# A change to a kernel

A Trainium2 kernel in raw Bass. Each change is traced through the code before it is run; then its result is given, and at the end why.

## The inputs

The reference program's inputs, by name, type and shape:

~~~text
x: float32 [32, 128, 2048]
itok_B_1_7: int32 [32]
itok_B_1_14: int32 [32]
L0_cond_weight: float32 [2048, 2048]
L0_cond_bias: float32 [2048]
L0_cond_lora_a_weights: float32 [8, 16, 2048]
L0_cond_lora_b_weights: float32 [8, 2048, 16]
L0_cond_scaling_factors: float32 [8]
L1_cond_weight: float32 [16, 2048, 2048]
~~~

## The kernel

This version passes the check below. Parts that the changes do not touch are left out, as marked.

~~~python
from contextlib import ExitStack
import concourse.bass as bass
from concourse import mybir
F32 = mybir.dt.float32
F32R = mybir.dt.float32r
I32 = mybir.dt.int32
ALU = mybir.AluOpType
P = 128
NB = 32
T = 16
HT = 8
G = 4
NG = 2
NQ = 8
NA = 8
RANK = 16
NW = 16
C1 = 4
PART = (1, 0, 3, 2)
NU = 8
K = 7
NRAW = 8
NS = 6
NOST = 4
IDS = 5 * NB + 3
STEP = 2048.0
WARM = 12
MM = 0.2267
STEP_US = 48 * MM
LEAD = 13.0
X_ROLE = {"b11": (0, 0), "b12": (0, 1), "b21": (1, 0), "b22": (1, 1)}
W_ROLE = {"a11": (0, 0), "a12": (0, 1), "a21": (1, 0), "a22": (1, 1)}
X_PLAIN = (("x", 0, 0), ("x", 1, 0), ("x", 0, 0), ("t", 0), ("x", 1, 1), ("x", 1, 1), ("t", 1))
X_ADDED = {2: (0, 1), 3: (1, 1), 4: (0, 1), 6: (1, 0)}
X_SAVED = {2: 0, 3: 1}
W_PLAIN = (("w", 0, 0), ("w", 0, 1), ("s", 0), ("s", 1), ("s", 2), ("s", 3), ("w", 1, 1))
UNIT = (1, 0, -1, 0, 1, 0, 1)
SLOT = ({"X": 0, "Y": 1, "Q": 2, "Z": 1}, {"X": 2, "Y": 1, "Q": 0, "Z": 1})
TARGET = ("X", "Y", "Q", "X", "X", "Z", "X")
HOME = {"Y": (0, 0), "Z": (0, 1), "X": (1, 0), "Q": (1, 1)}
MADE_OF = ((1, 0), (1, 1), (0, 0), (0, 1))
MADE_AS = (2, 0, 1, 3)
MADE_FROM = 10.0
MADE_EVERY = 18.0
class Eight:
    t = ("b11", "b21", "b11", "b21", "b12", "b22", "b12", "b22")
    w = ("a11", "a12", "a21", "a22", "a11", "a12", "a21", "a22")
# ... lines 48 to 55 left out
    w_need = ("a11", "a12", "a21", "a22")
    w_done = (("a11", 4), ("a12", 5), ("a21", 6), ("a22", 7))
class Seven:
# ... lines 59 to 65 left out
    last = {0: 1, 1: 5, 3: 4, 2: 6}
    x_need = ("b11", "b12", "b22", "b21")
    x_done = (("b11", 3), ("b12", 4), ("b22", 5), ("b21", 6))
    w_need = ("a21", "a22", "a11", "a12")
    w_done = (("a21", 3), ("a11", 4), ("a12", 5), ("a22", 6))
PLAIN = (0, 1)
FORM = [Eight if q in PLAIN else Seven for q in range(NG * K)]
STEPS = [(q, i) for q in range(NG * K) for i in range(len(FORM[q].t))]
NSTEP = len(STEPS)
BEGIN = [STEPS.index((q, 0)) for q in range(NG * K)]
MADE = [(role, h) for role in FORM[2].w_need for h in range(2)]
def last_step(q, blk):
    return BEGIN[q] + FORM[q].last[blk]
def evicts(s):
    q, i = STEPS[s]
    return FORM[q].blk[i] is not None
# ... lines 82 to 88 left out
        before = [u for u in range(s) if sets[u] == side]
# ... lines 90 to 105 left out
SETS, X_SLOT, X_STEP, PRIOR_EV, PRIOR_X = place_steps()
def place_tiles(needs, dones):
    slots, freed = [dict(zip(needs[0], range(4)))], [{}]
    for q in range(1, NG * K):
        was = dones[q - 1]
        slots.append({role: slots[-1][old] for role, (old, _) in zip(needs[q], was)})
        freed.append({role: (old, BEGIN[q - 1] + i) for role, (old, i) in zip(needs[q], was)})
    return slots, freed
XS, X_FREED = place_tiles([f.x_need for f in FORM], [f.x_done for f in FORM])
WS, W_FREED = place_tiles([f.w_need for f in FORM], [f.w_done for f in FORM])
# ... lines 116 to 143 left out
def cost_of(b):
    if b[0] == "S":
        return (12 if b[4] == 0 else 6) * MM
    return {"W": 12 * MM, "LA": 2.1, "LB": 0.24}[b[0]]
def program(nc, xt, x1, a0, w0, w1, bt, bias, ids, scal, eye, out):
    blocks = plan_blocks()
    at = {b: n for n, b in enumerate(blocks)}
# ... lines 151 to 155 left out
    end1 = te[at["W", NSTEP - 1, 3]]
    def t_of(s):
        if s < 0:
            return s * STEP_US
        return ts[at["W", s, 0]] if s < NSTEP else end1 + (s - NSTEP) * STEP_US
    def ev_key(s, ot):
        return te[at["W", s, ot if s == NSTEP - 1 else 3]] + 0.4 + 0.1 * ot
    def made_key(p):
        return MADE_FROM + MADE_EVERY * p
    def s_slot(b):
        return (3 * b[3] + b[4]) % NS
    def yadd_key(q, ot):
        key = te[at["LB", q, ot]] + 0.3
        if q == 0 and ot >= HT:
            key = max(key, end1 + (7.4 if ot < 12 else 17.0) + 0.2 * ot)
        return key
    def first_free(n):
        if n < 4:
            return max(s for s in range(NSTEP) if X_SLOT[s] == n // 2)
        return max(w for w in range(2 * NSTEP) if w % 3 == n - 4) // 2
    splits = []
    for s, (q, i) in enumerate(STEPS):
        for h in range(2):
            key = t_of(s) + (24 * h - 48) * MM + (3.2 if FORM[q] is Seven and (i, h) == (4, 0) else 0.25)
            splits.append((key - (6.0 if s == 0 else 0.0), "W", (s, h)))
        if X_STEP[s] == s:
            for c in range(2):
                splits.append((t_of(s - 1) + 0.2 + 1.6 * c - (6.0 if s == 0 else 0.0), "T", (s, c)))
    weights = [b for b in blocks if b[0] == "S"]
    for n, b in enumerate(weights):
        if n >= NS:
# ... lines 187 to 191 left out
        key = end1 + 0.2 + 1.5 * (n - 2) if 2 <= n < NS else free + 0.2
# ... lines 193 to 215 left out
    splits.sort(key=lambda t: (t[0], t[1], t[2]))
    number = {(kind, *index): n for n, (_, kind, index) in enumerate(splits)}
    split_key = {(kind, *index): key for key, kind, index in splits}
    def lo_key(*what):
        return split_key[what] + 1.2
    loads = []
    for q in range(NG * K):
        n = q % K
        for role in X_ROLE:
            for c in range(2):
                if q == 0:
                    key = -30.0 + {"b11": 1.5, "b21": 6.0, "b12": 16.0, "b22": 18.0}[role] + 1.2 * c
                else:
                    key = lo_key("T", X_FREED[q][role][1], c) + 1.5
                loads.append((key, "x", (q, role, c)))
                if n in X_SAVED:
                    loads.append((key + 22.0, "xsave", (q, role, c)))
        for role in W_ROLE:
            for h in range(2):
                if q == 0:
                    key = -30.0 + {"a11": 1.0, "a12": 4.0, "a21": 10.0, "a22": 13.0}[role] + 1.2 * h
                else:
                    key = lo_key("W", W_FREED[q][role][1], h) + 1.5
                loads.append((key, "w", (q, role, h)))
    for p in range(8):
        for i in range(4):
            loads.append((made_key(p) - 12.0 + 0.1 * i, "made", (p, i)))
        for i, after in ((1, 3.0), (0, 6.0), (2, 9.0), (3, 12.0)):
            loads.append((made_key(p) + after, "keep", (p, i)))
    tile_no = [None] * NRAW
    free_at = []
    for role in ("a21", "a11", "a12", "a22"):
# ... lines 248 to 254 left out
    for key, kind, index in splits:
        if kind not in ("S", "BS"):
            continue
        what = (kind, *index)
# ... lines 259 to 261 left out
        raw_fill[what] = fills[k]
        loads.append((free_at[k], "raw", what))
        raw_user[k], free_at[k] = what, key + 1.5
    adds, sums = [], []
    for q in range(NG * K):
        n, s0 = q % K, BEGIN[q]
        for role in ("a11", "a22"):
            for h in range(2):
                if UNIT[n]:
                    if q == 0:
                        key = {"a11": -28.0, "a22": 0.0}[role] + 4.0 * h
                    else:
                        key = lo_key("W", W_FREED[q][role][1], h) + 11.0
                    adds.append((key, "unit", (q, role, h)))
        if n in X_ADDED:
            for role in X_ROLE:
                for c in range(2):
                    adds.append((lo_key("T", X_FREED[q][role][1], c) + 10.5, "acc", (q, role, c)))
        if FORM[q] is Eight:
            continue
        for h in range(2):
            adds.append((t_of(s0 - 2 + h) + 0.3, "s1", (q, h)))
            adds.append((t_of(s0 + h) + 0.3, "s2", (q, h)))
            adds.append((t_of(s0 + 2) + 0.3 + 2.5 * h, "s4", (q, h)))
            adds.append((t_of(s0 + 3) + 0.3 + 2.5 * h, "s3", (q, h)))
        for c in range(2):
            sums.append((t_of(s0 - 1) + 6.0 + 0.1 * c, "t3", (q, c)))
            sums.append((t_of(s0 - 1) + 8.3 if c == 0 else t_of(s0) + 6.5, "t2", (q, c)))
            sums.append((t_of(s0) + 8.0 + 0.1 * c, "t4", (q, c)))
            sums.append((t_of(s0 + 1) + 8.0 + 0.1 * c, "t1", (q, c)))
# ... lines 292 to 299 left out
                for name, (q, i) in (("z", z_at[blk]), ("w", w_at[blk])):
                    sums.append((t_of(BEGIN[q] + i) + 8.3 + 0.1 * oh, name, (g, blk, oh)))
    for p in range(8):
        for i, kind in enumerate(("m1", "m2", "m3", "m4")):
            adds.append((made_key(p) + 3.0 * i, kind, (p,)))
    for key, kind, index in splits:
        if kind == "S" and index[2] // 2 == PART[index[1]]:
            adds.append((key - 1.0, "eye", index))
    adds.sort(key=lambda t: (t[0], t[1], t[2]))
    pool_no, count = {}, 0
    for _, kind, index in adds:
        if kind != "acc":
            count += 1
            pool_no[(kind, *index)] = count
    sums.sort()
# ... lines 315 to 324 left out
    def out_no(q, kc, b):
        return (q * C1 + kc) * G + b
# ... lines 327 to 366 left out
    loads.sort(key=lambda t: (t[0], t[1], t[2]))
    with ExitStack() as ctx:
        def sem(name):
            return ctx.enter_context(nc.semaphore(name))
        def sb(name, shape, dt=F32, where=ctx):
            return where.enter_context(nc.sbuf_tensor(name, shape, dt))
# ... lines 373 to 375 left out
        sorted_f = sb("sorted_f", [P, NB])
# ... lines 377 to 381 left out
            acc = sb("acc", [P, 3, 4, 2048], where=one)
            xb = sb("xb", [P, 4, 2, 1024], where=one)
            wb = sb("wb", [P, 4, 2, 1024], where=one)
            tx = sb("tx", [P, 2, 2, 2048], F32R, where=one)
# ... lines 386 to 397 left out
        wide = first[0:NB, 0:P]
# ... lines 399 to 407 left out
        below, put, ones = (first[0:NB, c:c + NB] for c in (812, 844, 876))
        rank, odd_i = first[0:NB, 908:909], first[0:NB, 912:912 + NB + 1].bitcast(I32)
        pick = acc[:, 1, 2, 0:NB * NA].rearrange("p (b a) -> p b a", a=NA)
        bank = [ctx.enter_context(nc.psum_tensor(f"acc{i}", [P, 512], F32)) for i in range(8)]
        acca = bank[7]
        s_ids = sem("s_ids")
        s_eye = sem("s_eye")
        s_const = sem("s_const")
# ... lines 416 to 418 left out
        s_put = sem("s_put")
        s_order = sem("s_order")
        s_mask = sem("s_mask")
        s_xb = [[sem(f"s_xb{i}_{c}") for c in range(2)] for i in range(4)]
        s_xa = [[sem(f"s_xa{i}_{c}") for c in range(2)] for i in range(4)]
        s_xv = [[sem(f"s_xv{i}_{c}") for c in range(2)] for i in range(4)]
        s_wb = [[sem(f"s_wb{i}_{c}") for c in range(2)] for i in range(4)]
        s_ml = [[sem(f"s_ml{i}_{c}") for c in range(4)] for i in range(2)]
        s_mv = [[sem(f"s_mv{i}_{c}") for c in range(4)] for i in range(2)]
        s_y0 = [[sem(f"s_y0_{i}_{c}") for c in range(4)] for i in range(3)]
        s_pool = sem("s_pool")
# ... lines 430 to 432 left out
        s_mm = sem("s_mm")
# ... lines 434 to 440 left out
        s_ya = sem("s_ya")
        s_ev1 = sem("s_ev1")
        s_out = [sem(f"s_out{i}") for i in range(NOST)]
        w_sums = nc.dram_tensor("w_sums", (4, 2, 2, 2, P, 1024), F32).ap()
        x_sums = nc.dram_tensor("x_sums", (NG, 2, 2, 2, 2, P, 1024), F32).ap()
        y0 = nc.dram_tensor("y0", (NB, 2, P, 1024), F32).ap()
        added_no, saved_no = {}, {}
        added, kept = [0] * 4, [0] * 4
        for q in range(NG * K):
            for role in X_ROLE:
                k = XS[q][role]
                if q % K in X_ADDED:
                    added[k] += 16
# ... lines 454 to 457 left out
        def x_tile(q, role, c):
            return xb[:, XS[q][role], c, :]
        def w_tile(q, role, h):
            return wb[:, WS[q][role], h, :]
        def x_ready(eng, q, role, c):
            if (q, role) in added_no:
                eng.wait_ge(s_xa[XS[q][role]][c], added_no[q, role])
            else:
                eng.wait_ge(s_xb[XS[q][role]][c], 16 * (q + 1))
        def x_saved(eng, q, role, c):
            if (q, role) in saved_no:
                eng.wait_ge(s_xv[XS[q][role]][c], saved_no[q, role])
        def w_loaded(eng, q, role, h):
            eng.wait_ge(s_wb[WS[q][role]][h], 16 * (q + 1))
        def w_ready(eng, q, role, h):
            if ("unit", q, role, h) in pool_no:
                eng.wait_ge(s_pool, pool_no["unit", q, role, h])
            else:
                w_loaded(eng, q, role, h)
        def ev_done(eng, s, ot):
            eng.wait_ge(s_copy if (s, ot) in by_copy else s_ev, ev_no[s, ot])
        def blk_view(slot, blk):
            return acc[:, slot, blk, :].rearrange("p (b m) -> p b m", b=G)
        def tile_view(slot, blk, ot):
            return blk_view(slot, blk)[:, :, P * ot:P * ot + P]
        def made_tile(p, i):
            c = (4 * (p % 2) + i) * 1024
            return acc[:, 2].rearrange("p k n -> p (k n)")[:, c:c + 1024]
        def made_loaded(eng, p, i):
            eng.wait_ge(s_ml[p % 2][i], 16 * (p // 2 + 1))
        def made_kept(eng, p, i):
            eng.wait_ge(s_mv[p % 2][i], 16 * (p // 2 + 1))
        def bank_at(s, ot):
            return bank[4 * SETS[s] + ot]
        def by_batch(t):
            return t[:].rearrange("p (b n) -> p b n", b=G)
        def lb_bank(q, ot):
            if ot < 8:
                return ot % 4
            return 4 + (ot % 4 if q else ot % 3)
        def la_bank(q):
            return bank[7] if q else bank[3]
        def acca_of(q, b):
            return la_bank(q)[32 * b:32 * b + 32, P * b:P * b + P]
        def s_bank(kc, b):
            return bank[4 * (kc % 2) + b]
        def x_half(q, kh, b):
            return ystage[:, 1, b, :] if (q, kh) == (0, 1) else xst[:, b, :]
        def load_order(eng, what, q):
            top = (NB, NW, NA, 2)[what]
            lo, hi = (G * q, G * q + G) if what < 3 else (q, q + 1)
            _, values = nc.values_load_multi_w_load_instructions(
                order_i[0:1, what, lo:hi], engines=[eng.engine], min_val=0, max_val=top - 1)
            return values
        def load_flags(eng, what, top):
            _, values = nc.values_load_multi_w_load_instructions(
                order_i[0:1, what, 0:NQ], engines=[eng.engine], min_val=0, max_val=top)
            return values
# ... lines 516 to 535 left out
        for n, (key, kind, index) in enumerate(splits):
            scalar_tasks.append((key, "hi", n, index))
            vector_tasks.append((key + 1.2, "lo", n, index))
        for key, s, ot in fast:
            scalar_tasks.append((key, "ev", 0, (s, ot)))
        for key, s, ot in slow:
            vector_tasks.append((key, "ev", 0, (s, ot)))
        for key, kind, index in sums:
# ... lines 544 to 554 left out
        scalar_tasks.sort(key=lambda t: (t[0], t[2], t[1], t[3]))
        vector_tasks.sort(key=lambda t: (t[0], t[2], t[1], t[3]))
        before_ev = {}
        for n, (_, what, _, index) in enumerate(vector_tasks):
# ... lines 559 to 568 left out
        def _(eng):
            registers = {}
            def order(what, q):
                if (what, q) not in registers:
                    registers.pop((what, q - 3), None)
                    registers[what, q] = load_order(eng, what, q)
                return registers[what, q]
            def load_x(q, role, c):
# ... lines 577 to 586 left out
                else:
# ... lines 588 to 590 left out
                    src = x_sums[g, i, k, j, c]
                eng.dma_start(x_tile(q, role, c), src).then_inc(s_xb[slot][c], 16)
            def save_x(q, role, c):
                k, j = X_ROLE[role]
                x_ready(eng, q, role, c)
                eng.dma_start(x_sums[q // K, X_SAVED[q % K], k, j, c], x_tile(q, role, c))\
                    .then_inc(s_xv[XS[q][role]][c], 16)
            def load_w(q, role, h):
                n = q % K
                if q:
                    eng.wait_ge(s_lo, number["W", W_FREED[q][role][1], h] + 1)
                o, k = W_ROLE[role]
                what = W_PLAIN[n]
                if what[0] == "w":
                    src = w0[2 * what[1] + o, 2 * what[2] + k, h]
                else:
                    if q < K:
                        made_kept(eng, MADE.index((role, h)), MADE_AS.index(what[1]))
                    src = w_sums[what[1], o, k, h]
                eng.dma_start(w_tile(q, role, h), src).then_inc(s_wb[WS[q][role]][h], 16)
            def load_made(p, i):
                role, h = MADE[p]
                o, k = W_ROLE[role]
                if p >= 2:
                    made_kept(eng, p - 2, i)
                    eng.wait_ge(s_pool, pool_no["m4", p - 2])
                big_o, big_k = MADE_OF[i]
                eng.dma_start(made_tile(p, i), w0[2 * big_o + o, 2 * big_k + k, h]).then_inc(s_ml[p % 2][i], 16)
            def keep_made(p, i):
                role, h = MADE[p]
                o, k = W_ROLE[role]
                eng.wait_ge(s_pool, pool_no[("m2", "m1", "m3", "m4")[i], p])
                eng.dma_start(w_sums[MADE_AS[i], o, k, h], made_tile(p, i)).then_inc(s_mv[p % 2][i], 16)
            def store_y0(g, name, blk):
                slot, (big_o, big_j) = SLOT[g][name], HOME[name]
                o, j = blk // 2, blk % 2
                if name == "Q":
                    for oh in range(2):
                        eng.wait_ge(s_sum, sum_no["w", g, blk, oh])
                else:
                    s = last_step(K * g + {"Y": 1, "Z": 5, "X": 6}[name], blk)
                    for ot in range(4):
                        ev_done(eng, s, ot)
                b0 = 16 * g + 4 * (2 * big_j + j)
                dst = y0[b0:b0 + G, big_o, :, 512 * o:512 * o + 512].rearrange("b p n -> p b n")
                eng.dma_start(dst, blk_view(slot, blk)).then_inc(s_y0[slot][blk], 16)
            def y0_stored(slot, blks=range(4)):
                for blk in blks:
                    eng.wait_ge(s_y0[slot][blk], 64 if slot == 1 else 32)
            def load_raw(what):
# ... lines 641 to 651 left out
                cond = {"cond": order(3, q)[0], "cond_hint": False} if j == 2 else {}
                eng.dma_start(raw[:, k, :], src, **cond).then_inc(s_raw[k], 16)
            eng.dma_start(ids_i, ids).then_inc(s_ids, 16)
            eng.dma_start(eye_s[:], eye).then_inc(s_eye, 16)
            ordered = False
            for key, kind, index in loads:
                if kind in ("raw", "la", "xs", "y") and not ordered:
                    ordered = True
                    eng.wait_ge(s_order, 4)
                if kind == "x":
                    if index[:2] != (0, "b11"):
# ... lines 663 to 684 left out
                elif kind == "xs":
# ... lines 686 to 692 left out
                    src = xt[bass.ds(order(0, q)[b], 1), kh].rearrange("a p n -> (a p) n")
                    eng.dma_start(x_half(q, kh, b), src).then_inc(s_xs[kh], 16)
                elif kind == "y":
                    q, half, part, b = index
# ... lines 697 to 702 left out
                    elif b == 0:
                        if part == 0:
                            eng.wait_ge(s_mm, at["LA", 0, 1] + 1)
                        y0_stored(2, (2 * part, 2 * part + 1))
                    done = s_ys[2 if part == 1 else half]
                    src = y0[bass.ds(order(0, q)[b], 1), half].rearrange("a p n -> (a p) n")
                    eng.dma_start(ystage[:, half, b, cols], src[:, cols]).then_inc(done, 16)
                elif kind == "out":
                    q, kc, b = index
# ... lines 712 to 722 left out
        def _(eng):
# ... lines 724 to 726 left out
            def beside(eng, s):
                if s in before_ev:
                    eng.wait_ge(*before_ev[s])
                eng.wait_ge(s_mm, at["W", s, 3] + 1)
            for key, kind, index in adds:
                if kind == "acc":
                    q, role, c = index
# ... lines 734 to 736 left out
                    eng.dma_start(x_tile(q, role, c), x1[q // K, 2 * big_k + k, 2 * big_j + j, c],
                                  accum_op=ALU.add).then_inc(s_xa[XS[q][role]][c], 16)
                    continue
                if kind == "unit":
                    q, role, h = index
                    w_loaded(eng, q, role, h)
                    v = w_tile(q, role, h).rearrange("p (s n) -> p s n", s=2)[:, :, 256 * h:256 * h + P]
                    ins = eng.tensor_tensor(v, v, eye_s[:], ALU.add if UNIT[q % K] > 0 else ALU.subtract)
                elif kind == "s1":
                    q, h = index
                    beside(eng, BEGIN[q] - 3 + h)
                    w_loaded(eng, q, "a21", h)
                    w_ready(eng, q, "a22", h)
                    a21, a22 = w_tile(q, "a21", h), w_tile(q, "a22", h)
                    ins = eng.tensor_tensor(a21, a21, a22, ALU.add)
                elif kind == "s2":
                    q, h = index
                    beside(eng, BEGIN[q] - 1 + h)
                    eng.wait_ge(s_lo, number["W", BEGIN[q], h] + 1)
                    eng.wait_ge(s_pool, pool_no["s1", q, h])
                    s1, a11 = w_tile(q, "a21", h), w_tile(q, "a11", h)
                    ins = eng.tensor_tensor(a11, s1, a11, ALU.subtract)
                elif kind == "s4":
                    q, h = index
                    beside(eng, BEGIN[q] + 1)
                    eng.wait_ge(s_lo, number["W", BEGIN[q] + 1, h] + 1)
                    eng.wait_ge(s_pool, pool_no["s2", q, h])
                    s2, a12 = w_tile(q, "a11", h), w_tile(q, "a12", h)
                    ins = eng.tensor_tensor(a12, a12, s2, ALU.subtract)
                elif kind == "s3":
                    q, h = index
                    beside(eng, BEGIN[q] + 2)
                    eng.wait_ge(s_lo, number["W", BEGIN[q] + 2, h] + 1)
                    eng.wait_ge(s_pool, pool_no["s4", q, h])
                    s2, a22 = w_tile(q, "a11", h), w_tile(q, "a22", h)
                    ins = eng.tensor_tensor(s2, a22, s2, ALU.subtract)
                elif kind in ("m1", "m2", "m3", "m4"):
                    p, = index
                    a21, a22, a11, a12 = (made_tile(p, i) for i in range(4))
                    if kind == "m1":
                        made_loaded(eng, p, 0)
                        made_loaded(eng, p, 1)
                        ins = eng.tensor_tensor(a22, a21, a22, ALU.subtract)
                    elif kind == "m2":
                        made_loaded(eng, p, 2)
                        eng.wait_ge(s_pool, pool_no["m1", p])
                        ins = eng.tensor_tensor(a21, a11, a21, ALU.add)
                    elif kind == "m3":
                        eng.wait_ge(s_pool, pool_no["m2", p])
                        ins = eng.tensor_tensor(a11, a11, a22, ALU.add)
                    else:
                        made_loaded(eng, p, 3)
                        eng.wait_ge(s_pool, pool_no["m3", p])
                        ins = eng.tensor_tensor(a12, a11, a12, ALU.subtract)
                else:
                    q, kc, u, j = index
                    what = ("S", q, kc, u, j)
                    eng.wait_ge(s_raw[raw_of[what]], raw_fill[what])
                    t, c = raw[:, raw_of[what], :], 2 * u % 4
                    for s2 in range(2):
                        v = t[:, 512 * s2 + P * (c + s2):512 * s2 + P * (c + s2) + P]
                        ins = eng.tensor_tensor(v, v, eye_s[:, 0], ALU.add)
                ins.then_inc(s_pool, 1)
        @block.scalar
        def _(eng):
            for c in range(2):
                eng.dma_start(x_tile(0, "b11", c), x1[0, 0, 0, c]).then_inc(s_xb[0][c], 16)
            eng.wait_ge(s_ones, 1)
            eng.copy(tiny[:, 1:2], tiny[:, 0:1])
            for key, what, n, index in scalar_tasks:
                if what == "ev1":
                    q, kc, b = index
                    if n >= NOST:
                        eng.wait_ge(s_out[n % NOST], 16 * (n // NOST))
                    eng.wait_ge(s_mm, at["S", q, kc, NU - 1, max(0, b - 1)] + 1)
                    eng.copy(ost[:, n % NOST, :], s_bank(kc, b)[:]).then_inc(s_ev1, 1)
                    continue
                if what == "ev":
# ... lines 815 to 819 left out
                        eng.wait_ge(s_y0[slot][blk], 16)
                    elif k == 2:
                        for p in (6, 7):
                            for i in range(4):
                                made_kept(eng, p, i)
                    eng.wait_ge(s_mm, at["W", s, ot] + 1)
                    eng.copy(tile_view(slot, blk, ot), by_batch(bank_at(s, ot))).then_inc(s_copy, 1)
                    continue
                kind = splits[n][1]
                if kind == "W":
# ... lines 830 to 833 left out
                    else:
                        eng.wait_ge(s_pool, pool_no[("s2", "s1", "s3", "s4")[i - 2], q, h])
                    tile = 2 * s + h - 3
                    if tile >= 0:
                        eng.wait_ge(s_mm, at["W", tile // 2, 2 * (tile % 2) + 1] + 1)
                elif kind == "T":
                    s, c = index
# ... lines 841 to 843 left out
                    else:
                        eng.wait_ge(s_sum, sum_no[{2: "t2", 3: "t1", 4: "t3", 6: "t4"}[i], q, c])
                    if PRIOR_X[s] is not None:
                        eng.wait_ge(s_mm, at["W", PRIOR_X[s], 3] + 1)
                elif kind == "Y":
                    q, half, b, part = index
                    last_ot = HT * half + (3 if part == 0 else 7)
                    eng.wait_ge(s_ya, T * q + last_ot + 1)
                    if q:
                        eng.wait_ge(s_mm, at["S", q - 1, C1 - 1, 7 if half else 3, 2] + 1)
                    elif half:
                        for blk in range(4):
# ... lines 856 to 873 left out
                else:
# ... lines 875 to 881 left out
                    if m >= 0:
                        eng.wait_ge(s_mm, at[weights[m + 1] if j == 1 else weights[m]] + 1)
                    else:
                        eng.wait_ge(s_mm, at["W", first_free(m + NS), 3] + 1)
                src, hi, _ = split_views(kind, index)
                eng.copy(hi, src).then_inc(s_hi, 1)
        @block.vector
        def _(eng):
# ... lines 890 to 894 left out
            eng.scalar_tensor_tensor(out=base, in0=row_f, scalar=float(NB), in1=index_row,
                                     op0=ALU.mult, op1=ALU.add).then_inc(s_key, 1)
            eng.wait_ge(s_count, 1)
            before, after = (acca[0:NB, c:c + NB + 1] for c in (0, NB + 1))
# ... lines 899 to 902 left out
            eng.scalar_tensor_tensor(out=pair, in0=odd_i, scalar=STEP, in1=after,
                                     op0=ALU.mult, op1=ALU.add).then_inc(s_key, 1)
            eng.wait_ge(s_key, 6)
            eng.scalar_tensor_tensor(out=key_t, in0=pair, scalar=STEP, in1=base,
                                     op0=ALU.min, op1=ALU.subtract).then_inc(s_key, 1)
            eng.wait_ge(s_key, 7)
            eng.tensor_scalar(below, key_t[:, 0:NB], key_t[:, NB:NB + 1], 0.0, ALU.is_gt, ALU.add, accum_out=rank)\
                .then_inc(s_key, 1)
            eng.wait_ge(s_key, 8)
            eng.tensor_scalar(put, places, rank[:, 0:1], None, ALU.is_equal).then_inc(s_key, 1)
            eng.tensor_copy(wide, id7_col.to_broadcast([NB, P])).then_inc(s_key, 1)
            for key, what, n, index in vector_tasks:
                if what == "order":
                    eng.wait_ge(s_put, 1)
                    eng.tensor_copy(order_i[:, 0:2, :].rearrange("p k b -> p (k b)"), acca[0:1, 128:128 + 2 * NB])\
                        .then_inc(s_order, 1)
                    eng.wait_ge(s_put, 2)
                    eng.tensor_copy(sorted_f[:], bank[6][:, 0:NB]).then_inc(s_order, 1)
                    eng.wait_ge(s_order, 2)
                    eng.tensor_copy(order_i[:, 2, :], sorted_f[0:1]).then_inc(s_order, 1)
                    quads = order_i[:, 1, :].rearrange("p (q b) -> p q b", b=G)
                    eng.tensor_tensor(order_i[:, 3, 0:NQ], quads[:, :, 2], quads[:, :, 3], ALU.not_equal)\
                        .then_inc(s_order, 1)
                    continue
                if what == "mask":
# ... lines 928 to 934 left out
                    eng.wait_ge(s_mask, 2)
                    eng.tensor_reduce(mask[:], pick, mybir.AxisListType.X, ALU.add).then_inc(s_mask, 1)
                    eng.wait_ge(s_mask, 3)
                    continue
                if what in ("t1", "t2", "t3", "t4"):
# ... lines 940 to 946 left out
                    elif what == "t2":
                        eng.wait_ge(s_lo, number["T", BEGIN[q], c] + 1)
                        eng.wait_ge(s_sum, sum_no["t3", q, c])
                        x_saved(eng, q, "b11", c)
                        ins = eng.tensor_tensor(b11, b11, b12, ALU.add)
                    elif what == "t4":
                        eng.wait_ge(s_lo, number["T", BEGIN[q] + 1, c] + 1)
                        eng.wait_ge(s_sum, sum_no["t2", q, c])
                        x_saved(eng, q, "b21", c)
                        ins = eng.tensor_tensor(b21, b21, b11, ALU.subtract)
# ... lines 957 to 1008 left out
                if what == "ev":
# ... lines 1010 to 1028 left out
                    else:
                        ev_done(eng, BEGIN[q] + {1: 0, 4: 3, 5: 2}[i], ot)
                    eng.wait_ge(s_mm, at["W", s, ot] + 1)
                    got = by_batch(bank_at(s, ot))
                    if k == 5 and opens:
# ... lines 1034 to 1043 left out
                if kind == "BS":
                    _, two = index[1:]
                    src = raw[0:2 * RANK, raw_of[(kind,) + index], :]
                    eng.tensor_tensor(bs[64:96, two, :], src, bs[0:32, two, :], ALU.subtract).then_inc(s_lo, 1)
                    continue
                src, hi, lo = split_views(kind, index)
                eng.tensor_tensor(lo, src, hi, ALU.subtract).then_inc(s_lo, 1)
        @block.tensor
        def _(eng):
# ... lines 1053 to 1058 left out
            ins.then_inc(s_count, 1)
            eng.wait_ge(s_hi, 1)
            for i in range(WARM):
                eng.matmul(bank[0][:], tx[:, 0, 0, 0:P], tx[:, 0, 0, 0:512], start=True, stop=True)
            for blk in blocks:
                if blk[0] == "W":
                    _, s, ot = blk
                    if blk == ("W", 0, 1):
                        eng.wait_ge(s_key, 9)
                        eng.matmul(acca[0:1, 128:128 + NB], index_col, put, start=True, stop=True)
                        eng.matmul(acca[0:1, 128 + NB:128 + 2 * NB], id14_col, put, start=True, stop=True)\
                            .then_inc(s_put, 1)
                        eng.wait_ge(s_key, 10)
                        eng.matmul(bank[6][:, 0:NB], wide, put, start=True, stop=True).then_inc(s_put, 1)
                    if blk == ("W", 1, 2):
                        eng.wait_ge(s_order, 2)
                    if blk == ("W", NSTEP - 8, 0):
                        eng.wait_ge(s_order, 4)
                        differ = load_flags(eng, 3, 1)
                    q, i = STEPS[s]
# ... lines 1079 to 1090 left out
                    for kt in range(4):
# ... lines 1092 to 1096 left out
                        ins = eng.matmul(dst, wl, xh, start=False, stop=(kt == 3), skip_group_check=True)
                    ins.then_inc(s_mm, 1)
                elif blk[0] == "LA":
                    _, q, kh = blk
# ... lines 1101 to 1181 left out
def kernel(x, itok_B_1_7, itok_B_1_14, L0_cond_weight, L0_cond_bias, L0_cond_lora_a_weights,
# ... lines 1183 to 1188 left out
    at = np.arange(NB)
# ... lines 1190 to 1198 left out
    arrays = {
# ... lines 1200 to 1207 left out
        "ids": c(np.hstack([np.tile(id14, (NB, 1)), id14[:, None], np.tile(at, (NB, 1)), at[:, None],
                            np.asarray(itok_B_1_7)[:, None], at[:, None] < at, STEP * (at[:, None] > at),
                            np.tile(places, (NB, 1))]).astype(np.int32)),
        "scal": c(np.broadcast_to(np.concatenate([np.asarray(L0_cond_scaling_factors), np.arange(NA)])
                                  .astype(np.float32), (P, 2 * NA))),
        "eye": np.tile(np.eye(P, dtype=np.float32), (1, 2)),
    }
    nc = bacc.Bacc("TRN2", target_bir_lowering=False, num_devices=1, dynamic_dma_scratch_size=1024)
    aps = {name: nc.dram_tensor(name, a.shape, mybir.dt.from_np(a.dtype), kind="ExternalInput").ap()
           for name, a in arrays.items()}
    o = nc.dram_tensor("out", (NB, P, T * P), F32, kind="ExternalOutput").ap()
# ... lines 1219 to 1222 left out
~~~

## The check

Each version is built for the chip and then run in the instruction-level simulator with its race detector on. The run must end, and the outputs must be finite and agree with the reference within bounds. A version can fail by a data race, a semaphore race, a deadlock, NaN or inf, wrong values, a read of memory that it has not written, or a refusal by the build. The simulator fills memory that was never written with NaN and refuses most reads of bytes that still belong to an earlier tile.

## Change 1, to the kernel above

~~~diff
--- before.py
+++ after.py
@@ -33,15 +33,16 @@
 X_PLAIN = (("x", 0, 0), ("x", 1, 0), ("x", 0, 0), ("t", 0), ("x", 1, 1), ("x", 1, 1), ("t", 1))
 X_ADDED = {2: (0, 1), 3: (1, 1), 4: (0, 1), 6: (1, 0)}
 X_SAVED = {2: 0, 3: 1}
-W_PLAIN = (("w", 0, 0), ("w", 0, 1), ("s", 0), ("s", 1), ("s", 2), ("s", 3), ("w", 1, 1))
+W_PLAIN = (("w", 0, 0), ("w", 0, 1), ("s", 0), ("s", 0), ("w", 0, 0), ("s", 0), ("w", 1, 1))
+W_ADDED = {3: ("w", 0, 0), 4: ("w", 1, 0), 5: ("s", 1)}
 UNIT = (1, 0, -1, 0, 1, 0, 1)
 SLOT = ({"X": 0, "Y": 1, "Q": 2, "Z": 1}, {"X": 2, "Y": 1, "Q": 0, "Z": 1})
 TARGET = ("X", "Y", "Q", "X", "X", "Z", "X")
 HOME = {"Y": (0, 0), "Z": (0, 1), "X": (1, 0), "Q": (1, 1)}
 MADE_OF = ((1, 0), (1, 1), (0, 0), (0, 1))
-MADE_AS = (2, 0, 1, 3)
+MADE_AS = {0: 0, 2: 1}
 MADE_FROM = 10.0
-MADE_EVERY = 18.0
+MADE_EVERY = 16.5
 class Eight:
     t = ("b11", "b21", "b11", "b21", "b12", "b22", "b12", "b22")
     w = ("a11", "a12", "a21", "a22", "a11", "a12", "a21", "a22")
@@ -66,9 +67,9 @@
     last = {0: 1, 1: 5, 3: 4, 2: 6}
     x_need = ("b11", "b12", "b22", "b21")
     x_done = (("b11", 3), ("b12", 4), ("b22", 5), ("b21", 6))
-    w_need = ("a21", "a22", "a11", "a12")
+    w_need = ("a11", "a21", "a22", "a12")
     w_done = (("a21", 3), ("a11", 4), ("a12", 5), ("a22", 6))
-PLAIN = (0, 1)
+PLAIN = (0,)
 FORM = [Eight if q in PLAIN else Seven for q in range(NG * K)]
 STEPS = [(q, i) for q in range(NG * K) for i in range(len(FORM[q].t))]
 NSTEP = len(STEPS)
@@ -173,14 +174,16 @@
         if n < 4:
             return max(s for s in range(NSTEP) if X_SLOT[s] == n // 2)
         return max(w for w in range(2 * NSTEP) if w % 3 == n - 4) // 2
+    def begins(s):
+        return -6.0 if s == 0 else 4.5 if s == 2 and FORM[0] is Seven else 0.0
     splits = []
     for s, (q, i) in enumerate(STEPS):
         for h in range(2):
             key = t_of(s) + (24 * h - 48) * MM + (3.2 if FORM[q] is Seven and (i, h) == (4, 0) else 0.25)
-            splits.append((key - (6.0 if s == 0 else 0.0), "W", (s, h)))
+            splits.append((key + begins(s), "W", (s, h)))
         if X_STEP[s] == s:
             for c in range(2):
-                splits.append((t_of(s - 1) + 0.2 + 1.6 * c - (6.0 if s == 0 else 0.0), "T", (s, c)))
+                splits.append((t_of(s - 1) + 0.2 + 1.6 * c + begins(s), "T", (s, c)))
     weights = [b for b in blocks if b[0] == "S"]
     for n, b in enumerate(weights):
         if n >= NS:
@@ -224,7 +227,10 @@
         for role in X_ROLE:
             for c in range(2):
                 if q == 0:
-                    key = -30.0 + {"b11": 1.5, "b21": 6.0, "b12": 16.0, "b22": 18.0}[role] + 1.2 * c
+                    at_first = {"b11": 1.5, "b21": 6.0, "b12": 16.0, "b22": 18.0}
+                    if FORM[0] is Seven:
+                        at_first = {"b11": 1.5, "b21": 6.0, "b12": 14.0, "b22": 12.0}
+                    key = -30.0 + at_first[role] + 1.2 * c
                 else:
                     key = lo_key("T", X_FREED[q][role][1], c) + 1.5
                 loads.append((key, "x", (q, role, c)))
@@ -233,15 +239,17 @@
         for role in W_ROLE:
             for h in range(2):
                 if q == 0:
-                    key = -30.0 + {"a11": 1.0, "a12": 4.0, "a21": 10.0, "a22": 13.0}[role] + 1.2 * h
+                    key = -30.0 + {"a11": 1.0, "a12": 4.0, "a21": 10.0, "a22": 11.0}[role] + 1.2 * h
+                    if FORM[0] is Eight and role == "a22":
+                        key += 2.0
                 else:
                     key = lo_key("W", W_FREED[q][role][1], h) + 1.5
                 loads.append((key, "w", (q, role, h)))
     for p in range(8):
         for i in range(4):
             loads.append((made_key(p) - 12.0 + 0.1 * i, "made", (p, i)))
-        for i, after in ((1, 3.0), (0, 6.0), (2, 9.0), (3, 12.0)):
-            loads.append((made_key(p) + after, "keep", (p, i)))
+        for i in MADE_AS:
+            loads.append((made_key(p) + 3.5 + 2.0 * i, "keep", (p, i)))
     tile_no = [None] * NRAW
     free_at = []
     for role in ("a21", "a11", "a12", "a22"):
@@ -262,17 +270,22 @@
         raw_fill[what] = fills[k]
         loads.append((free_at[k], "raw", what))
         raw_user[k], free_at[k] = what, key + 1.5
-    adds, sums = [], []
+    adds, sums, last_unit = [], [], {}
     for q in range(NG * K):
         n, s0 = q % K, BEGIN[q]
         for role in ("a11", "a22"):
             for h in range(2):
                 if UNIT[n]:
                     if q == 0:
-                        key = {"a11": -28.0, "a22": 0.0}[role] + 4.0 * h
-                    else:
-                        key = lo_key("W", W_FREED[q][role][1], h) + 11.0
+                        key = {"a11": -28.0, "a22": 10.0 if FORM[0] is Seven else 0.0}[role] + 4.0 * h
+                    else:
+                        key = lo_key("W", W_FREED[q][role][1], h) + (19.5 if n in W_ADDED else 9.5)
+                        last_unit[q, role, h] = key
                     adds.append((key, "unit", (q, role, h)))
+        if n in W_ADDED:
+            for role in W_ROLE:
+                for h in range(2):
+                    adds.append((lo_key("W", W_FREED[q][role][1], h) + 9.5, "wacc", (q, role, h)))
         if n in X_ADDED:
             for role in X_ROLE:
                 for c in range(2):
@@ -280,11 +293,22 @@
         if FORM[q] is Eight:
             continue
         for h in range(2):
-            adds.append((t_of(s0 - 2 + h) + 0.3, "s1", (q, h)))
-            adds.append((t_of(s0 + h) + 0.3, "s2", (q, h)))
+            if q == 0:
+                adds.append((11.0 + 4.0 * h, "s1", (q, h)))
+                adds.append((16.0 + 3.0 * h, "s2", (q, h)))
+            else:
+                begin = t_of(s0 - 2 + h + (n in W_ADDED)) + 0.3
+                adds.append((max(begin, last_unit.get((q, "a22", h), begin) + 0.1), "s1", (q, h)))
+                adds.append((t_of(s0 + h) + 0.4, "s2", (q, h)))
             adds.append((t_of(s0 + 2) + 0.3 + 2.5 * h, "s4", (q, h)))
             adds.append((t_of(s0 + 3) + 0.3 + 2.5 * h, "s3", (q, h)))
         for c in range(2):
+            if q == 0:
+                sums.append((t_of(1) + 0.5 + 1.5 * c, "t3", (q, c)))
+                sums.append((t_of(1) + 1.0 + 1.5 * c, "t2", (q, c)))
+                sums.append((t_of(1) + 8.0 + 0.1 * c, "t4", (q, c)))
+                sums.append((t_of(1) + 9.0 + 0.1 * c, "t1", (q, c)))
+                continue
             sums.append((t_of(s0 - 1) + 6.0 + 0.1 * c, "t3", (q, c)))
             sums.append((t_of(s0 - 1) + 8.3 if c == 0 else t_of(s0) + 6.5, "t2", (q, c)))
             sums.append((t_of(s0) + 8.0 + 0.1 * c, "t4", (q, c)))
@@ -300,15 +324,15 @@
                 for name, (q, i) in (("z", z_at[blk]), ("w", w_at[blk])):
                     sums.append((t_of(BEGIN[q] + i) + 8.3 + 0.1 * oh, name, (g, blk, oh)))
     for p in range(8):
-        for i, kind in enumerate(("m1", "m2", "m3", "m4")):
-            adds.append((made_key(p) + 3.0 * i, kind, (p,)))
+        for i, kind in enumerate(("m1", "m2")):
+            adds.append((made_key(p) + 4.0 * i, kind, (p,)))
     for key, kind, index in splits:
         if kind == "S" and index[2] // 2 == PART[index[1]]:
             adds.append((key - 1.0, "eye", index))
     adds.sort(key=lambda t: (t[0], t[1], t[2]))
     pool_no, count = {}, 0
     for _, kind, index in adds:
-        if kind != "acc":
+        if kind not in ("acc", "wacc"):
             count += 1
             pool_no[(kind, *index)] = count
     sums.sort()
@@ -409,7 +433,8 @@
         rank, odd_i = first[0:NB, 908:909], first[0:NB, 912:912 + NB + 1].bitcast(I32)
         pick = acc[:, 1, 2, 0:NB * NA].rearrange("p (b a) -> p b a", a=NA)
         bank = [ctx.enter_context(nc.psum_tensor(f"acc{i}", [P, 512], F32)) for i in range(8)]
-        acca = bank[7]
+        spare = 4 * (1 - SETS[0])
+        acca, order_at = bank[spare + 3], bank[spare + 2]
         s_ids = sem("s_ids")
         s_eye = sem("s_eye")
         s_const = sem("s_const")
@@ -423,6 +448,7 @@
         s_xa = [[sem(f"s_xa{i}_{c}") for c in range(2)] for i in range(4)]
         s_xv = [[sem(f"s_xv{i}_{c}") for c in range(2)] for i in range(4)]
         s_wb = [[sem(f"s_wb{i}_{c}") for c in range(2)] for i in range(4)]
+        s_wa = [[sem(f"s_wa{i}_{c}") for c in range(2)] for i in range(4)]
         s_ml = [[sem(f"s_ml{i}_{c}") for c in range(4)] for i in range(2)]
         s_mv = [[sem(f"s_mv{i}_{c}") for c in range(4)] for i in range(2)]
         s_y0 = [[sem(f"s_y0_{i}_{c}") for c in range(4)] for i in range(3)]
@@ -441,12 +467,16 @@
         s_ya = sem("s_ya")
         s_ev1 = sem("s_ev1")
         s_out = [sem(f"s_out{i}") for i in range(NOST)]
-        w_sums = nc.dram_tensor("w_sums", (4, 2, 2, 2, P, 1024), F32).ap()
+        w_sums = nc.dram_tensor("w_sums", (2, 2, 2, 2, P, 1024), F32).ap()
         x_sums = nc.dram_tensor("x_sums", (NG, 2, 2, 2, 2, P, 1024), F32).ap()
         y0 = nc.dram_tensor("y0", (NB, 2, P, 1024), F32).ap()
-        added_no, saved_no = {}, {}
-        added, kept = [0] * 4, [0] * 4
+        added_no, saved_no, summed_no = {}, {}, {}
+        added, kept, summed = [0] * 4, [0] * 4, [0] * 4
         for q in range(NG * K):
+            for role in W_ROLE:
+                if q % K in W_ADDED:
+                    summed[WS[q][role]] += 16
+                    summed_no[q, role] = summed[WS[q][role]]
             for role in X_ROLE:
                 k = XS[q][role]
                 if q % K in X_ADDED:
@@ -468,7 +498,10 @@
             if (q, role) in saved_no:
                 eng.wait_ge(s_xv[XS[q][role]][c], saved_no[q, role])
         def w_loaded(eng, q, role, h):
-            eng.wait_ge(s_wb[WS[q][role]][h], 16 * (q + 1))
+            if (q, role) in summed_no:
+                eng.wait_ge(s_wa[WS[q][role]][h], summed_no[q, role])
+            else:
+                eng.wait_ge(s_wb[WS[q][role]][h], 16 * (q + 1))
         def w_ready(eng, q, role, h):
             if ("unit", q, role, h) in pool_no:
                 eng.wait_ge(s_pool, pool_no["unit", q, role, h])
@@ -487,6 +520,13 @@
             eng.wait_ge(s_ml[p % 2][i], 16 * (p // 2 + 1))
         def made_kept(eng, p, i):
             eng.wait_ge(s_mv[p % 2][i], 16 * (p // 2 + 1))
+        def w_source(eng, q, what, role, h):
+            o, k = W_ROLE[role]
+            if what[0] == "w":
+                return w0[2 * what[1] + o, 2 * what[2] + k, h]
+            if q < K:
+                made_kept(eng, MADE.index((role, h)), 2 * what[1])
+            return w_sums[what[1], o, k, h]
         def bank_at(s, ot):
             return bank[4 * SETS[s] + ot]
         def by_batch(t):
@@ -596,30 +636,24 @@
                 eng.dma_start(x_sums[q // K, X_SAVED[q % K], k, j, c], x_tile(q, role, c))\
                     .then_inc(s_xv[XS[q][role]][c], 16)
             def load_w(q, role, h):
-                n = q % K
                 if q:
                     eng.wait_ge(s_lo, number["W", W_FREED[q][role][1], h] + 1)
-                o, k = W_ROLE[role]
-                what = W_PLAIN[n]
-                if what[0] == "w":
-                    src = w0[2 * what[1] + o, 2 * what[2] + k, h]
-                else:
-                    if q < K:
-                        made_kept(eng, MADE.index((role, h)), MADE_AS.index(what[1]))
-                    src = w_sums[what[1], o, k, h]
+                src = w_source(eng, q, W_PLAIN[q % K], role, h)
                 eng.dma_start(w_tile(q, role, h), src).then_inc(s_wb[WS[q][role]][h], 16)
             def load_made(p, i):
                 role, h = MADE[p]
                 o, k = W_ROLE[role]
                 if p >= 2:
-                    made_kept(eng, p - 2, i)
-                    eng.wait_ge(s_pool, pool_no["m4", p - 2])
+                    if i in MADE_AS:
+                        made_kept(eng, p - 2, i)
+                    else:
+                        eng.wait_ge(s_pool, pool_no[("m1", "m2")[i // 2], p - 2])
                 big_o, big_k = MADE_OF[i]
                 eng.dma_start(made_tile(p, i), w0[2 * big_o + o, 2 * big_k + k, h]).then_inc(s_ml[p % 2][i], 16)
             def keep_made(p, i):
                 role, h = MADE[p]
                 o, k = W_ROLE[role]
-                eng.wait_ge(s_pool, pool_no[("m2", "m1", "m3", "m4")[i], p])
+                eng.wait_ge(s_pool, pool_no[("m1", "m2")[i // 2], p])
                 eng.dma_start(w_sums[MADE_AS[i], o, k, h], made_tile(p, i)).then_inc(s_mv[p % 2][i], 16)
             def store_y0(g, name, blk):
                 slot, (big_o, big_j) = SLOT[g][name], HOME[name]
@@ -727,7 +761,8 @@
             def beside(eng, s):
                 if s in before_ev:
                     eng.wait_ge(*before_ev[s])
-                eng.wait_ge(s_mm, at["W", s, 3] + 1)
+                if s >= 0:
+                    eng.wait_ge(s_mm, at["W", s, 3] + 1)
             for key, kind, index in adds:
                 if kind == "acc":
                     q, role, c = index
@@ -737,6 +772,12 @@
                     eng.dma_start(x_tile(q, role, c), x1[q // K, 2 * big_k + k, 2 * big_j + j, c],
                                   accum_op=ALU.add).then_inc(s_xa[XS[q][role]][c], 16)
                     continue
+                if kind == "wacc":
+                    q, role, h = index
+                    src = w_source(eng, q, W_ADDED[q % K], role, h)
+                    eng.wait_ge(s_wb[WS[q][role]][h], 16 * (q + 1))
+                    eng.dma_start(w_tile(q, role, h), src, accum_op=ALU.add).then_inc(s_wa[WS[q][role]][h], 16)
+                    continue
                 if kind == "unit":
                     q, role, h = index
                     w_loaded(eng, q, role, h)
@@ -744,14 +785,15 @@
                     ins = eng.tensor_tensor(v, v, eye_s[:], ALU.add if UNIT[q % K] > 0 else ALU.subtract)
                 elif kind == "s1":
                     q, h = index
-                    beside(eng, BEGIN[q] - 3 + h)
+                    beside(eng, BEGIN[q] - 3 + h + (q % K in W_ADDED))
                     w_loaded(eng, q, "a21", h)
                     w_ready(eng, q, "a22", h)
                     a21, a22 = w_tile(q, "a21", h), w_tile(q, "a22", h)
                     ins = eng.tensor_tensor(a21, a21, a22, ALU.add)
                 elif kind == "s2":
                     q, h = index
-                    beside(eng, BEGIN[q] - 1 + h)
+                    if q:
+                        beside(eng, BEGIN[q] - 1 + h)
                     eng.wait_ge(s_lo, number["W", BEGIN[q], h] + 1)
                     eng.wait_ge(s_pool, pool_no["s1", q, h])
                     s1, a11 = w_tile(q, "a21", h), w_tile(q, "a11", h)
@@ -770,24 +812,12 @@
                     eng.wait_ge(s_pool, pool_no["s4", q, h])
                     s2, a22 = w_tile(q, "a11", h), w_tile(q, "a22", h)
                     ins = eng.tensor_tensor(s2, a22, s2, ALU.subtract)
-                elif kind in ("m1", "m2", "m3", "m4"):
+                elif kind in ("m1", "m2"):
                     p, = index
-                    a21, a22, a11, a12 = (made_tile(p, i) for i in range(4))
-                    if kind == "m1":
-                        made_loaded(eng, p, 0)
-                        made_loaded(eng, p, 1)
-                        ins = eng.tensor_tensor(a22, a21, a22, ALU.subtract)
-                    elif kind == "m2":
-                        made_loaded(eng, p, 2)
-                        eng.wait_ge(s_pool, pool_no["m1", p])
-                        ins = eng.tensor_tensor(a21, a11, a21, ALU.add)
-                    elif kind == "m3":
-                        eng.wait_ge(s_pool, pool_no["m2", p])
-                        ins = eng.tensor_tensor(a11, a11, a22, ALU.add)
-                    else:
-                        made_loaded(eng, p, 3)
-                        eng.wait_ge(s_pool, pool_no["m3", p])
-                        ins = eng.tensor_tensor(a12, a11, a12, ALU.subtract)
+                    i = 0 if kind == "m1" else 2
+                    made_loaded(eng, p, i)
+                    made_loaded(eng, p, i + 1)
+                    ins = eng.tensor_tensor(made_tile(p, i), made_tile(p, i), made_tile(p, i + 1), ALU.subtract)
                 else:
                     q, kc, u, j = index
                     what = ("S", q, kc, u, j)
@@ -820,7 +850,7 @@
                         eng.wait_ge(s_y0[slot][blk], 16)
                     elif k == 2:
                         for p in (6, 7):
-                            for i in range(4):
+                            for i in MADE_AS:
                                 made_kept(eng, p, i)
                     eng.wait_ge(s_mm, at["W", s, ot] + 1)
                     eng.copy(tile_view(slot, blk, ot), by_batch(bank_at(s, ot))).then_inc(s_copy, 1)
@@ -917,7 +947,7 @@
                     eng.tensor_copy(order_i[:, 0:2, :].rearrange("p k b -> p (k b)"), acca[0:1, 128:128 + 2 * NB])\
                         .then_inc(s_order, 1)
                     eng.wait_ge(s_put, 2)
-                    eng.tensor_copy(sorted_f[:], bank[6][:, 0:NB]).then_inc(s_order, 1)
+                    eng.tensor_copy(sorted_f[:], order_at[:, 0:NB]).then_inc(s_order, 1)
                     eng.wait_ge(s_order, 2)
                     eng.tensor_copy(order_i[:, 2, :], sorted_f[0:1]).then_inc(s_order, 1)
                     quads = order_i[:, 1, :].rearrange("p (q b) -> p q b", b=G)
@@ -1059,7 +1089,7 @@
             ins.then_inc(s_count, 1)
             eng.wait_ge(s_hi, 1)
             for i in range(WARM):
-                eng.matmul(bank[0][:], tx[:, 0, 0, 0:P], tx[:, 0, 0, 0:512], start=True, stop=True)
+                eng.matmul(bank_at(0, 0)[:], tx[:, X_SLOT[0], 0, 0:P], tx[:, X_SLOT[0], 0, 0:512], start=True, stop=True)
             for blk in blocks:
                 if blk[0] == "W":
                     _, s, ot = blk
@@ -1069,7 +1099,7 @@
                         eng.matmul(acca[0:1, 128 + NB:128 + 2 * NB], id14_col, put, start=True, stop=True)\
                             .then_inc(s_put, 1)
                         eng.wait_ge(s_key, 10)
-                        eng.matmul(bank[6][:, 0:NB], wide, put, start=True, stop=True).then_inc(s_put, 1)
+                        eng.matmul(order_at[:, 0:NB], wide, put, start=True, stop=True).then_inc(s_put, 1)
                     if blk == ("W", 1, 2):
                         eng.wait_ge(s_order, 2)
                     if blk == ("W", NSTEP - 8, 0):
~~~

### Trace

1. The diff in order:
 - `W_PLAIN`, `W_ADDED`, `MADE_AS`, `MADE_EVERY`: sources of the weight sums.
 - `w_need` of `Seven`, `PLAIN = (0,)`: slots of wb; q=1 changes form.
 - `begins`, `at_first`, `keep`: schedule keys.
 - `adds`, `sums`: new `wacc`, `s1` and `unit` keys, m3 and m4 gone, `pool_no` skips `wacc`.
 - `acca`, `order_at`: PSUM banks from `spare`.
 - `s_wa`, `summed_no`, `w_loaded`, `w_source`: a new semaphore set and the load source.
 - `load_made`, `keep_made`, `beside`, pool code, the scalar wait on made tiles, the order copy, the warm-up matmul.

2. Do the sums keep their values? Call the blocks of w0 A00, A01, A10, A11. The old code gave s0=A10-A11, s1=A00+A10-A11, s2=A00+A10, s3=A00+A10-A11-A01. The new m1 writes tile 0 = A10-A11 (`MADE_OF` 0 and 1), and m2 writes tile 2 = A00-A01. `MADE_AS` stores them as 0 and 1.
 - n=2: s0.
 - n=3: s0 + A00.
 - n=4: A00 + A10.
 - n=5: s0 + A00 - A01.
 All four equal the old ones, and `2*what[1]` gives tile 0 or 2. `w_sums` has first size 2 and indices 0 and 1.

3. The made tiles: p=0 and p=2 share tiles. `load_made(2,0)` waits `made_kept(0,0)`; `load_made(2,1)` waits m1 of p=0, the only reader of tile 1; tile 3 waits m2. Keys on the sync queue: load for p=2 at 43-12=31, keeps of p=0 at 13.5 and 17.5, so the producers stand first. Last, p=7: m1 at 125.5, keeps at 129 and 133. The eviction for k=2 waits on tiles 0 and 2 of p=6 and 7. Could it overwrite tile 1 or 3 while m1 or m2 reads it? The keep waits m1 or m2, which reads both tiles of its pair, so the wait covers them. Nothing increments `s_mv[..][1]` now, and no printed line waits on it.

4. Slots for q=1: `Eight.w_done` zipped with the new order gives a11 freed at step 4, a21 at 5, a22 at 6, a12 at 7. NSTEP is 8+13·7=99. `s1` of q=1, h=0 waits `beside(5)` and the a22 load, which waits lo of step 6, h 0. That split needs the matmuls of step 4 (tile 9), so no circle. Seven to Seven: a11 freed at s0-4, a21 at s0-3, a22 at s0-2, a12 at s0-1, each role once per q. MADE becomes a11, a21, a22, a12. `load_w(2,"a11",0)` has key near 112 and its keep 13.5; a12 (p=6) near 144 against 112.5. The keep precedes on the same queue.

5. Does `wacc` race? It waits `s_wb >= 16*(q+1)`, so the load has landed in full before the accumulate is issued. The Trainium skill (DMA page) warns that an accumulate beside another access of the same bytes loses writes and that the completion semaphore is the order; both sides have one here. Readers go through `w_loaded`, which now waits `s_wa`; `unit` does so before its add, and `s1` waits a21 directly and a22 by `w_ready`. The next load of the slot waits the lo split of the last use, which follows those readers. The DMA is issued from GpSimd, the engine the DMA page requires for accumulate, with the fp32 form `acc` already has.

6. Semaphore counts: a slot's `s_wa` gets 16 per added q, and `summed` runs along slots, as `WS` permutes. For one slot: q=3 gives 16, q=4 32, q=5 48, q=10 64. Can the q=4 increment meet the wait for 16? It is issued only after the q=4 load, which waits the lo split whose inputs already waited for 16. The values stay ordered. Eight more semaphores leave the visible total under the 256 on the core, of which some are reserved.

7. Can `wacc` stall the pool queue for ever? For a22 its key is about t(s0-2)+0.07+5.44h, while `s1` comes at t(s0-1+h)+0.4, later. For n=4 the unit is 10 after `wacc`, near t(s0-1)-0.8+5.44h, still before `s1`. For a12 the `wacc` comes near t(s0-1)+0.07 and its split near t(s0)+0.25. The load it waits on has a key 8 earlier. For n=5 the source wait is on keeps near 133 at most, long past. `s1` h=1 and `s2` h=0 both fall near t(s0)+0.4; `s2` h=0 needs only `s1` h=0, so either order works. Not a cycle.

8. w_sums read from GpSimd at q=12 has no wait (`q < K` fails), but the same queue waited `made_kept(p,2)` for all eight tiles at q=5. Sync did so for tile 0 at q=2, 3 and 5. Both reads are ordered behind the writes.

9. PSUM: `spare` is the set that step 0 does not use. `("W",1,2)` waits `s_order >= 2`, which follows both copies, so step 2's writes to bank spare+2 and spare+3 come after the reads. If `SETS[0]` is 0 this is the old 7 and 6. The warm-up reads `tx` at `X_SLOT[0]`, after `s_hi >= 1`; the first split is T of step 0 (offset 0.2 against 0.25). The hard-coded end banks in `la_bank` and `lb_bank` depend on `place_steps`, which is left out; whether the last set stays the same is not shown.

10. q=1 in the form `Seven`: it targets Y in slot 1, as q=8 does; `store_y0` takes `last_step` from the form. `pick` lies in slot 1, block 2, used by the mask; its key is left out. `s2` of q=1 writes a11 after lo of step 8, and n=1 has no unit, so `w_ready` falls to `w_loaded`. `beside` with a negative step is reached only for q=0, which is `Eight`.

11. Weighing: the riskiest new access is the accumulate into a weight tile, closed by the `s_wb` wait before it and `s_wa` in `w_loaded`. Sums agree, tiles are reused behind the right pool counts, and queue keys put producers first. The remaining doubt is the hidden placement of sets at the end and hidden evictions. The forecast is a pass.

Verdict before the run: it passes the check (chance of passing: 80 in 100).

### Result

The version passed the check. It also gave the right result on a Trainium2 chip.

## Why change 1 passed

A near version deadlocked:

~~~text
DeadlockException: Deadlock detected!
simulate(): machine quiescent with 7 timeline(s) still parked — deadlock:
  Core 0: PL waits for an instruction of its own.
  Core 0: PL is stuck at I-9998 (TensorTensor, kernel.py:790): s_pool (Sem177) is 30 and must be >= 32. PL I-9998 (TensorTensor, kernel.py:790) would add 1, but PL is stuck at it; 313 more instructions would add to it.
  Core 0: ACT is stuck at I-11512 (EventSemaphore, just before kernel.py:915): s_xa3_0 (Sem123) is 0 and must be >= 16. PL I-10013 (DMACopy, kernel.py:770) would add 16, but comes 8 instructions after I-9998, where PL is stuck; 7 more instructions would add to it.
[cut]
~~~

From that version to this one:

~~~diff
--- before.py
+++ after.py
@@ -271,5 +271,5 @@
         loads.append((free_at[k], "raw", what))
         raw_user[k], free_at[k] = what, key + 1.5
-    adds, sums = [], []
+    adds, sums, last_unit = [], [], {}
     for q in range(NG * K):
         n, s0 = q % K, BEGIN[q]
@@ -280,5 +280,6 @@
                         key = {"a11": -28.0, "a22": 10.0 if FORM[0] is Seven else 0.0}[role] + 4.0 * h
                     else:
-                        key = lo_key("W", W_FREED[q][role][1], h) + (19.5 if n in W_ADDED else 11.0)
+                        key = lo_key("W", W_FREED[q][role][1], h) + (19.5 if n in W_ADDED else 9.5)
+                        last_unit[q, role, h] = key
                     adds.append((key, "unit", (q, role, h)))
         if n in W_ADDED:
@@ -297,5 +298,6 @@
                 adds.append((16.0 + 3.0 * h, "s2", (q, h)))
             else:
-                adds.append((t_of(s0 - 2 + h + (n in W_ADDED)) + 0.3, "s1", (q, h)))
+                begin = t_of(s0 - 2 + h + (n in W_ADDED)) + 0.3
+                adds.append((max(begin, last_unit.get((q, "a22", h), begin) + 0.1), "s1", (q, h)))
                 adds.append((t_of(s0 + h) + 0.4, "s2", (q, h)))
             adds.append((t_of(s0 + 2) + 0.3 + 2.5 * h, "s4", (q, h)))
@@ -305,6 +307,6 @@
                 sums.append((t_of(1) + 0.5 + 1.5 * c, "t3", (q, c)))
                 sums.append((t_of(1) + 1.0 + 1.5 * c, "t2", (q, c)))
-                sums.append((t_of(2) + 2.0 + 0.1 * c, "t4", (q, c)))
-                sums.append((t_of(2) + 6.0 + 0.1 * c, "t1", (q, c)))
+                sums.append((t_of(1) + 8.0 + 0.1 * c, "t4", (q, c)))
+                sums.append((t_of(1) + 9.0 + 0.1 * c, "t1", (q, c)))
                 continue
             sums.append((t_of(s0 - 1) + 6.0 + 0.1 * c, "t3", (q, c)))
~~~

The fragile place is the order of two entries on the Pool queue. `s1` calls `w_ready(eng, q, "a22", h)`, which waits on `s_pool` for the `unit` add of the same tile, also a Pool instruction. The code's rule is that this `unit` must have the smaller key.

The new `w_need` frees a22 at step s0-2 of a `Seven` predecessor; before it was s0-3, whose split for h=0 carries the offset 3.2, so `+ 11.0` put the unit near t(s0-3)+4.52, ahead of `s1` at t(s0-2)+0.3. With the new order the same 11.0 gives t(s0-2)+1.57 for h=0, behind `s1`.

The near version kept 11.0, and its message fits q=2. Before that `s1` come 4 units of q=0, 16 made operations, 8 sums of q=1 and the 2 a11 units of q=2, which is 30. `s1` would be number 31 and waits for 32, the a22 unit behind it: "s_pool (Sem177) is 30 and must be >= 32", "PL waits for an instruction of its own". ACT is stuck only as a consequence.

Here `9.5` puts the unit at t(s0-2)+0.07. `max(begin, last_unit.get((q, "a22", h), begin) + 0.1)` also forces `s1` behind it, whatever the block times. The simulator and the chip run both passed.

The trace in hindsight. The forecast was right, but no step tested the decisive pair. Step 7 compared `wacc` and `unit` with `s1` only for `W_ADDED` passes, and step 4 took q=1, which has no unit. The pair at q=2, `unit` of a22 before `s1`, was never keyed, though step 4 had the needed fact that a22 is freed at s0-2.

Step 7's "`s1` comes at t(s0-1+h)+0.4" is right for n=3 and n=5, which have no unit, so the `get` falls back to `begin` and adds 0.1. For n=4 it is 0.1 too late: the unit's key plus 0.1 is below `begin`, so the key is t(s0-1+h)+0.3. The order the step draws from it still holds.

Steps 9 and 10 left the hidden bank placement and evictions open; the pass shows no failure there.

To carry over. When a change moves the step at which a tile slot is freed, recompute the sort keys of every instruction on one queue that waits on a count from that same queue, for the first pass that has both the producer and the waiter.
